# A change to a kernel

A Trainium2 kernel in raw Bass. Each change is traced through the code before it is run; then its result is given, and at the end why.

## The inputs

From the reference program:

~~~python
kernel_name = 'mk_seq_postln_d2_jaxref_r8_36e66a'
~~~

The reference program's inputs, by name, type and shape:

~~~text
L0_attn_x: float32 [4, 512, 512]
L0_attn_Wqkv: float32 [512, 384]
L0_attn_bqkv: float32 [384]
L0_attn_Wo: float32 [128, 512]
L0_attn_bo: float32 [512]
L0_ffn_gate_w: float32 [2048, 512]
L0_ffn_gate_scale: float32 [2048, 1]
L0_ffn_up_w: float32 [2048, 512]
L0_ffn_up_scale: float32 [2048, 1]
L0_ffn_down_w: float32 [512, 2048]
L0_ffn_down_scale: float32 [512, 1]
L1_attn_Wqkv: float32 [512, 384]
L1_attn_bqkv: float32 [384]
L1_attn_Wo: float32 [128, 512]
L1_attn_bo: float32 [512]
L1_ffn_w1: float32 [1376, 512]
L1_ffn_w2: float32 [1376, 512]
L1_ffn_w3: float32 [512, 1376]
~~~

## The kernel

This version passes the check below. Parts that the changes do not touch are left out, as marked.

~~~python
from contextlib import ExitStack
import numpy as np
import concourse.bass as bass
from concourse import mybir
F32 = mybir.dt.float32
F16 = mybir.dt.float16
BF16 = mybir.dt.bfloat16
F8 = mybir.dt.float8e4
I32 = mybir.dt.int32
ALU = mybir.AluOpType
ACT = mybir.ActivationFunctionType
AX = mybir.AxisListType
RMAX = bass.bass_isa.ReduceOp.max
P = 128
B, SEQ, H = 4, 512, 512
D = H // 4
KT = H // P
TT = SEQ // P
F0 = 2048
NT0 = F0 // P
F1 = 1376
NT1 = -(-F1 // P)
LASTROWS = F1 - (NT1 - 1) * P
# ... lines 24 to 26 left out
STRIPE = NT1 * P
SBLK = STRIPE // BLK
NSTR = 2 * KT * NT1 * P // STRIPE
# ... lines 30 to 37 left out
                -0.28444138169288635, -0.18477343022823334, -0.09105003625154495, 0.0,
                0.07958029955625534, 0.16093020141124725, 0.24611230194568634,
                0.33791524171829224, 0.44070982933044434, 0.5626170039176941,
                0.7229568362236023, 1.0], np.float32)
BOUNDS = (NF4[:-1] + NF4[1:]) * np.float32(0.5)
# ... lines 43 to 53 stand in the diff
def build(nc, io):
    ctx = ExitStack()
    with ctx:
        def sb(name, shape, dt=F32):
            return ctx.enter_context(nc.sbuf_tensor(name, shape, dt))
# ... lines 59 to 63 left out
        x_nat = sb("x_nat", [P, B * TT * H])
        xh = sb("xh", [P, KT, B * SEQ], F16)
        xl = sb("xl", [P, KT, B * SEQ], F16)
# ... lines 67 to 69 left out
        sring = sb("sring", [P, 2, SEQ])
        wqkv = sb("wqkv", [P, 1536])
        wo = sb("wo", [P, H])
        bo_bc = sb("bo_bc", [P, H])
        sc_bc = sb("sc_bc", [P, H])
# ... lines 75 to 80 left out
        g_sc = sb("g_sc", [P, NT0])
        u_sc = sb("u_sc", [P, NT0])
        g1_sc = sb("g1_sc", [P, NT1])
        u1_sc = sb("u1_sc", [P, NT1])
# ... lines 85 to 94 left out
        NAM = 2 * KT * NT1 * 2 + 2 * PBLK
# ... lines 96 to 103 left out
        tg = view(reg_t, 0, 4096, F16).rearrange("p (k f) -> p k f", k=KT)
        tu = view(reg_t, 4096, 4096, F16).rearrange("p (k f) -> p k f", k=KT)
        td = view(reg_t, 8192, 2048, F8).rearrange("p (k f) -> p k f", k=NT0)
        xs = view(reg_t, 10240, 2048)
        below = [view(reg_t, 10240 + 1024 * i, 1024, BF16) for i in range(2)]
        w3h = view(reg_t, 0, 2816, F16).rearrange("p (k f) -> p k f", k=NT1)
        w3l = view(reg_t, 2816, 2816, F16).rearrange("p (k f) -> p k f", k=NT1)
        hh1 = view(reg_t, 5632, 2816, F16).rearrange("p (k f) -> p k f", k=NT1)
        hl1 = view(reg_t, 8448, 2816, F16).rearrange("p (k f) -> p k f", k=NT1)
        w12h = view(reg_a, 0, 5632, F16).rearrange("p (s f) -> p s f", f=P)
        w12l = view(reg_a, 5632, 5632, F16).rearrange("p (s f) -> p s f", f=P)
# ... lines 115 to 141 left out
        bank = [ctx.enter_context(nc.psum_tensor(f"bank{i}", [P, 512], F32)) for i in range(8)]
# ... lines 143 to 145 left out
        g_ps, u_ps = bank[0:2], bank[2:4]
# ... lines 147 to 162 left out
        v_tern = sem("v_tern")
# ... lines 164 to 173 left out
        class AttnSems:
            def __init__(self, tag):
# ... lines 176 to 183 left out
                self.q_sb = sem(tag + "_q_sb")
                self.k_sb = sem(tag + "_k_sb")
                self.v_sb = sem(tag + "_v_sb")
# ... lines 187 to 192 left out
                self.y_rd = sem(tag + "_y_rd")
                self.ln = sem(tag + "_ln")
                self.xhi = sem(tag + "_xhi")
                self.xlo = sem(tag + "_xlo")
        class FfnSems:
            def __init__(self, tag):
                self.g_mm = sem(tag + "_g_mm")
                self.u_mm = sem(tag + "_u_mm")
# ... lines 201 to 203 left out
                self.silu = sem(tag + "_silu")
# ... lines 205 to 207 left out
                self.y_rd = sem(tag + "_y_rd")
                self.ln = sem(tag + "_ln")
# ... lines 210 to 212 left out
                self.xlo = sem(tag + "_xlo")
        class QuantSems:
            def __init__(self, tag):
# ... lines 216 to 222 left out
                self.tq_a = sem(tag + "_tq_a")
                self.tq_d = sem(tag + "_tq_d")
        at = [AttnSems(f"a{l}") for l in range(2)]
        ff = [FfnSems(f"f{l}") for l in range(2)]
        nf = QuantSems("nf")
# ... lines 228 to 249 left out
        def _(sp):
            sp.dma_start(wqkv[:, :].rearrange("p (k f) -> p k f", k=KT), io["wqkv"][0]).then_inc(s_w0, 16)
# ... lines 252 to 275 left out
            sp.wait_ge(at[0].y_mm, B * TT)
            sp.dma_start(wo[:, :], io["wo"][1]).then_inc(s_w1, 16)
            sp.wait_ge(at[0].xb, B * TT)
# ... lines 279 to 283 left out
            def copy_x(b):
                sp.wait_ge(ff[0].ln, b + 1)
                o = b * (TT * H)
                dst = x_nat[:, o:o + TT * H] if isinstance(b, int) else x_nat[:, bass.ds(o, TT * H)]
                sp.dma_start(dst, xs).then_inc(ff[0].xcp, 16)
# ... lines 289 to 291 left out
            sp.wait_ge(nf.rel, NB)
            load_stripe(1)
            with sp.Fori(1, B) as b:
                sp.wait_ge(nf.rel, b * (2 * NB))
                load_stripe(b * 2)
                copy_x(b - 1)
                sp.wait_ge(nf.rel, b * (2 * NB) + NB)
# ... lines 299 to 302 left out
            sp.wait_ge(nf.rel, NSTR * NB)
            load_w3(2, am3[0], s_am3[0])
            sp.wait_ge(nf.dq, NSTR)
# ... lines 306 to 310 left out
            for c in range(1, len(w3_part)):
                if c == 1:
                    sp.wait_ge(at[1].v_mm, B)
# ... lines 314 to 316 left out
            with sp.Fori(0, B) as b:
                sp.wait_ge(ff[1].ln, b + 1)
                sp.dma_start(io["out"][bass.ds(b, 1), :, :, :].rearrange("a p t f -> p (a t) f"),
                             x_nat[:, bass.ds(b * (TT * H), TT * H)].rearrange("p (t f) -> p t f", t=TT)
# ... lines 321 to 323 left out
        def _(pool):
# ... lines 325 to 333 left out
            def add_bo(l, b):
                a = at[l]
                for t in range(TT):
                    v = x_nat[:, (b * TT + t) * H:(b * TT + t + 1) * H]
# ... lines 338 to 344 left out
            def lo0(n, j):
                f = ff[0]
# ... lines 347 to 349 left out
            def norm_stripe(s):
                pool.wait_ge(s_nraw, 16 * (s + 1))
                v = nraw.rearrange("p (b c) -> p b c", c=BLK)
                r = rc[:, bass.ds(s * SBLK, SBLK)].unsqueeze(2).to_broadcast([P, SBLK, BLK])
                pool.tensor_tensor(v, v, r, ALU.mult).then_inc(nf.xn, 1)
            def add_x(b):
                f = ff[0]
                pool.wait_ge(f.y_rd, 4 * b + 4)
                for t in range(TT):
                    off = (b * TT + t) * H
                    xn = x_nat[:, bass.ds(off, H)] if not isinstance(b, int) else x_nat[:, off:off + H]
                    tile = xs[:, t * H:(t + 1) * H]
                    m = pool.tensor_tensor(tile, tile, xn, ALU.add)
                m.then_inc(f.xb, 1)
# ... lines 364 to 370 stand in the diff
                    if j == SPLIT:
                        norm_stripe(2 * b + 1)
                    if j == 1 and not first:
                        add_x(b - 1)
# ... lines 375 to 391 left out
            for b in range(B):
                pool.wait_ge(ff[0].xcp, 16 * (b + 1))
                pool.wait_ge(ff[0].xlo, 4 * (b + 1))
# ... lines 395 to 399 left out
            def body1(b, first):
                f = ff[1]
                for j in range(NT1):
                    n = b * NT1 + j
                    pool.wait_ge(f.hi, n + 1)
# ... lines 405 to 413 stand in the diff
                body1(b, False)
        @block.scalar
        def _(act):
            def load_xT(b):
# ... lines 418 to 426 left out
            def compare(m, c):
# ... lines 428 to 431 left out
                wait(act, v_tern, i - 1)
# ... lines 433 to 435 left out
            def q_evac(l, b):
                a, u = at[l], bufs[l]
                act.wait_ge(a.q_mm, b + 1)
                sc = SCALE if l == 0 else fac[:, 7:8]
                act.activation(u["qT"], q_ps[:, :], ACT.Identity, bias=bqs[:, l:l + 1], scale=sc).then_inc(a.q_sb, 1)
            def x_hi(a, kt, src, b):
                act.activation(xh[:, kt, bass.ds(b * SEQ, SEQ)] if not isinstance(b, int) else
                               xh[:, kt, b * SEQ:(b + 1) * SEQ], src[:, :], ACT.Copy, scale=XSCALE).then_inc(a.xhi, 1)
            def attention(l):
                a, u = at[l], bufs[l]
# ... lines 446 to 450 left out
                for b in range(B):
# ... lines 452 to 464 left out
                    if l == 1 and b == 0:
                        act.wait_ge(ff[0].xcp, 16 * B)
# ... lines 467 to 478 left out
                    elif l == 1:
                        last_x_hi(ff[0])
# ... lines 481 to 487 left out
            def last_x_hi(a):
                for kt in range(KT):
                    act.wait_ge(a.xt_mm, 4 * (B - 1) + kt + 1)
                    x_hi(a, kt, roll[kt], B - 1)
# ... lines 492 to 504 left out
            def w3_hi(c):
                t, half, b0, nb = w3_part[c]
                w = nb * BLK
                act.wait_ge(n3.dq, c + 1)
                if half == 0:
                    wait(act, n3.tq_mm, 8 * t)
                act.activation(n3h[:, half * STRIPE:half * STRIPE + w], nacc[:, 0:w], ACT.Copy).then_inc(n3.hi, 1)
            def w3_tq_hi(i):
                t, r, s0, ns = tq3_groups[i]
                act.wait_ge(n3.tq_mm, 2 * i + 1)
                act.activation(w3h[:, s0:s0 + ns, (2 * t + r) * P:(2 * t + r + 1) * P],
                               tq3_bank(i, 0)[:, :].bitcast(F16)[:, 0:ns * P].rearrange(
                                   "p (s f) -> p s f", f=P), ACT.Copy).then_inc(n3.tq_a, 1)
            def ffn0():
                f = ff[0]
                def tq_hi(s, j):
                    e = (j + 1) % 2
                    for i, (pb, s0, ns) in enumerate(((g_ps[e], 0, 8), (g_ps[1 - e], 8, 3))):
                        act.wait_ge(f.tq_mm, 4 * s + (1, 3)[i])
                        act.activation(w12h[:, bass.ds(s * NT1 + s0, ns), :],
                                       pb[:, :].bitcast(F16)[:, 0:ns * P].rearrange("p (s f) -> p s f", f=P),
                                       ACT.Copy).then_inc(nf.tq_a, 1)
                def body(b, first):
                    for j in range(NT0):
                        n = b * NT0 + j
                        half = int(j >= SPLIT)
                        s = 2 * b + half
                        act.wait_ge(f.g_mm, n + 1)
# ... lines 533 to 538 stand in the diff
                                act.wait_ge(nf.xn, s + 1)
                            m = s * NB + k
                            if not (first and half == 0 and k < 2):
                                act.wait_ge(nf.stt, m - 1)
                            act.activation(nrel[(k + half) % 2], nraw, ACT.Relu, scale=BIG,
                                           bias=-BIG * float(BOUNDS[k])).then_inc(nf.rel, 1)
# ... lines 545 to 552 stand in the diff
                            wait(act, f.tq_mm, 4 * sd if not (first and j == SPLIT) else 0)
                            act.activation(nhi, nacc, ACT.Copy).then_inc(nf.hi, 1)
                        if j == 2 and not first:
                            tq_hi(2 * b - 1, j)
                        if j == SPLIT + 2:
                            tq_hi(2 * b, j)
                        if j == 6 and not first:
                            for kt, pb in enumerate((g_ps[1], u_ps[1], g_ps[0], u_ps[0])):
# ... lines 561 to 565 left out
                act.wait_ge(nf.dq, NSTR)
                act.wait_ge(f.tq_mm, 4 * (NSTR - 1))
                act.activation(nhi, nacc, ACT.Copy).then_inc(nf.hi, 1)
                tq_hi(NSTR - 1, NT0 - 1)
            def ffn1():
                f = ff[1]
                def body(b, first):
                    for j in range(NT1):
                        n = b * NT1 + j
                        act.wait_ge(f.g_mm, n + 1)
                        if not first or j >= 2:
# ... lines 577 to 596 stand in the diff
                        relus_w3(3, 0, NB)
                        w3_hi(3)
                        for i in range(4, 8):
                            w3_tq_hi(i)
                body(0, True)
# ... lines 602 to 608 left out
        def _(pe):
            def operands(l, b):
                if l == 0:
                    return [(wqkv[:, :].rearrange("p (k f) -> p k f", k=KT), xT, 0)]
                wh = wq_h.rearrange("p (k f) -> p k f", k=KT)
                wl = wq_l.rearrange("p (k f) -> p k f", k=KT)
                return [(wh, xh, b * SEQ), (wh, xl, b * SEQ), (wl, xh, b * SEQ)]
            def project_qk(l, b):
                a = at[l]
                if l == 0:
                    pe.wait_ge(s_xT, 16 * (b + 1))
                else:
                    pe.wait_ge(ff[0].xlo, 4 * (b + 1))
                passes = operands(l, b)
                np_ = KT * len(passes)
                for part, (ps, mm, used) in enumerate(((q_ps, a.q_mm, a.q_sb), (k_ps, a.k_mm, a.k_sb))):
                    wait(pe, used, b)
                    i = 0
                    for kt in range(KT):
                        for w, x, c0 in passes:
                            m = pe.matmul(ps[:, :], w[:, kt, part * D:(part + 1) * D], x[:, kt, c0:c0 + SEQ],
                                          start=(i == 0), stop=(i == np_ - 1))
                            i += 1
                    m.then_inc(mm, 1)
            def project_v(l, b):
                a = at[l]
                passes = operands(l, b)
                np_ = KT * len(passes)
                wait(pe, a.v_sb, b)
                for t in range(TT):
                    i = 0
                    for kt in range(KT):
                        for w, x, c0 in passes:
                            m = pe.matmul(v_ps[:, t * D:(t + 1) * D], x[:, kt, c0 + t * P:c0 + (t + 1) * P],
# ... lines 643 to 645 left out
            def transpose_x(src, done, banks, kts):
                for kt in kts:
                    for t in range(TT):
                        m = pe.transpose(banks[kt][:, t * P:(t + 1) * P], src[:, t * H + kt * P:t * H + (kt + 1) * P],
                                         idf[:, :])
                    m.then_inc(done, 1)
            def attention(l):
                a, u = at[l], bufs[l]
                project_qk(l, 0)
                project_v(l, 0)
                for b in range(B):
                    pe.wait_ge(a.q_sb, b + 1)
                    pe.wait_ge(a.k_sb, b + 1)
                    if l == 1 and b == 0:
                        pe.wait_ge(ff[0].y_rd, 4 * B)
                    for t in range(TT):
                        wait(pe, a.y_rd, 4 * (b - 1) + t + 1)
                        pe.matmul(roll[t][:, :], u["qT"][:, t * P:(t + 1) * P], u["kT"], start=True,
# ... lines 664 to 669 stand in the diff
                        pe.matmul(misc_ps[:, 0:3], ones[:, :], asum3[:, :], start=True, stop=True).then_inc(t_misc, 1)
                    if l == 1 and b == 1:
                        pe.wait_ge(v_diag, 1)
                        pe.wait_ge(a.o_sb, b)
                        for t in range(2):
# ... lines 675 to 677 left out
                    pe.wait_ge(a.exp, 4 * b + 4)
                    for kt in range(KT):
                        for t in range(TT):
                            m = pe.transpose(roll[kt][:, t * P:(t + 1) * P], u["pr"][:, t, kt * P:(kt + 1) * P],
                                             idf[:, :])
# ... lines 683 to 688 stand in the diff
                    if l == 1 and b == 1:
                        pe.wait_ge(v_sc1, 1)
                    for kt in range(KT):
                        pe.wait_ge((a.pt_a, a.pt_d)[kt % 2], 2 * b + kt // 2 + 1)
                        m = pe.matmul(o_ps[:, :], u["v"][:, kt * D:(kt + 1) * D], u["pT"][:, kt, :],
                                      start=(kt == 0), stop=(kt == KT - 1))
                    m.then_inc(a.o_mm, 1)
                    if b >= 1:
                        pe.wait_ge(a.ln, b)
                        transpose_x(x_nat[:, (b - 1) * TT * H:b * TT * H], a.xt_mm, roll, range(KT))
                    elif l == 1:
                        pe.wait_ge(ff[0].xcp, 16 * B)
                        transpose_x(x_nat[:, (B - 1) * TT * H:B * TT * H], ff[0].xt_mm, roll, range(KT))
                    pe.wait_ge(a.o_sb, b + 1)
                    for t in range(TT):
                        if l == 1 and b == 0:
                            pe.wait_ge(ff[0].xlo, 4 * (B - 1) + t + 1)
# ... lines 706 to 711 stand in the diff
                transpose_x(x_nat[:, (B - 1) * TT * H:B * TT * H], a.xt_mm, roll, range(KT))
            def ffn0():
                f = ff[0]
                def down(n, j):
                    pe.wait_ge(f.lo, n + 1)
                    pe.ldweights(hring[:, j % 4, 0:P], tile_position=(0, 0))
                    pe.wait_ge(v_tern, 12)
                    for part, ring in enumerate((hring, lring)):
                        for t in range(TT):
                            m = pe.matmul(y_ps[t][:, :], ring[:, j % 4, t * P:(t + 1) * P], td[:, j, :],
                                          start=(j == 0 and part == 0), stop=(j == NT0 - 1 and part == 1))
                    m.then_inc(f.d_mm, 1)
                def tq(s, j, n, full):
                    e = (j + 1) % 2
                    pe.wait_ge(nf.lo, s + 1)
                    for i, (pb, src, s0, ns, used, d) in enumerate(
                            ((g_ps[e], nhi, 0, 8, f.silu, 0), (u_ps[e], nlo, 0, 8, f.h, 0),
                             (g_ps[1 - e], nhi, 8, 3, f.silu, 1), (u_ps[1 - e], nlo, 8, 3, f.h, 1))):
                        pe.wait_ge(used, n + d)
                        for k in range(ns):
                            m = pe.transpose(pb[:, :].bitcast(F16)[:, k * P:(k + 1) * P],
# ... lines 733 to 770 stand in the diff
                        if j == SPLIT + 2:
                            tq(2 * b, j, n, True)
                        if j == 6 and not first:
                            pe.wait_ge(f.ln, b)
                            for kt, (pb, used, d) in enumerate(((g_ps[1], f.silu, 0), (u_ps[1], f.h, 0),
                                                                (g_ps[0], f.silu, 1), (u_ps[0], f.h, 1))):
                                pe.wait_ge(used, n + d)
# ... lines 778 to 780 left out
                    body(b, False)
                for j in (NT0 - 2, NT0 - 1):
                    down((B - 1) * NT0 + j, j)
                tq(NSTR - 1, NT0 - 1, B * NT0 - 1, True)
# ... lines 785 to 813 stand in the diff
                            if half:
                                pe.wait_ge(f.silu, NT1)
                                pe.wait_ge(f.h, NT1)
                                transpose_w3(range(4, 8))
                            for used in (n3.tq_a, n3.tq_d):
                                pe.wait_ge(used, 4 * (half + 1))
                            down(b, half * 2 * P, 2 * P, half)
                    else:
                        pe.wait_ge(f.y_rd, 4 * b)
                        down(b, 0, H, 1)
                def down(b, c0, w, last):
                    for j in range(NT1):
                        rows = P if j < NT1 - 1 else LASTROWS
                        pe.wait_ge(f.lo, b * NT1 + j + 1)
                        for part, (hp, wp) in enumerate(((hh1, w3h), (hh1, w3l), (hl1, w3h))):
                            for t in range(TT):
                                m = pe.matmul(y_ps[t][:, c0:c0 + w], hp[0:rows, j, t * P:(t + 1) * P],
                                              wp[0:rows, j, c0:c0 + w],
                                              start=(j == 0 and part == 0), stop=(j == NT1 - 1 and part == 2))
                        if last:
                            m.then_inc(f.d_mm, 1)
                def transpose_w3(groups):
                    for i in groups:
                        t, r, s0, ns = tq3_groups[i]
                        if i % 4 == 0:
                            pe.wait_ge(n3.lo, 2 * t + 2)
                        for part, (src, used) in enumerate(((n3h, n3.tq_a), (n3l, n3.tq_d))):
                            wait(pe, used, i - 1)
                            for k in range(ns):
                                c = r * F1 + (s0 + k) * P
                                m = pe.transpose(tq3_bank(i, part)[:, :].bitcast(F16)[:, k * P:(k + 1) * P],
# ... lines 845 to 853 left out
            pe.wait_ge(nf.tq_a, 2 * NSTR)
            pe.wait_ge(nf.tq_d, 2 * NSTR)
# ... lines 856 to 859 left out
        def _(dve):
# ... lines 861 to 871 left out
            def tern(m, c):
# ... lines 873 to 876 left out
                STT(out=tern_dst(m, c), in0=raw2[n % 2], scalar=thr[:, m, 0:1], in1=below[i % 2], op0=ALU.is_ge,
                    op1=ALU.subtract, **tern_mode(m)).then_inc(v_tern, 1)
# ... lines 879 to 920 left out
            def layernorm(src, dst, done):
                ln_stats(src)
                ln_rsqrt()
                ln_apply(src, dst, done)
            def x_lo(a, kt, src, b):
                c = slice(b * SEQ, (b + 1) * SEQ) if isinstance(b, int) else bass.ds(b * SEQ, SEQ)
                STT(out=xl[:, kt, c], in0=src[:, :], scalar=XSCALE, in1=xh[:, kt, c], op0=ALU.mult,
                    op1=ALU.subtract).then_inc(a.xlo, 1)
            def attention(l):
                a, u = at[l], bufs[l]
                def k_evac(b):
                    dve.wait_ge(a.k_mm, b + 1)
                    if l == 0:
                        TS(u["kT"], k_ps[:, :], bcol[:, 0, 1:2], None, ALU.add).then_inc(a.k_sb, 1)
                    else:
                        TS(u["kT"], k_ps[:, :], fac[:, 6:7], bcol[:, 1, 1:2], ALU.mult, ALU.add).then_inc(a.k_sb, 1)
                def v_evac(b):
# ... lines 938 to 942 left out
                    if l == 0:
                        TTo(out, src, bias, ALU.add).then_inc(a.v_sb, 1)
                    else:
                        STT(out=out, in0=src, scalar=fac[:, 6:7], in1=bias, op0=ALU.mult,
                            op1=ALU.add).then_inc(a.v_sb, 1)
                def tile(b):
                    return lambda t: x_nat[:, (b * TT + t) * H:(b * TT + t + 1) * H]
                k_evac(0)
                v_evac(0)
                for b in range(B):
# ... lines 953 to 957 left out
                    if b >= 1:
                        layernorm(tile(b - 1), tile(b - 1), a.ln)
                    elif l == 1:
                        xs_tile = lambda t: xs[:, t * H:(t + 1) * H]
                        dve.wait_ge(ff[0].xb, B)
                        layernorm(xs_tile, xs_tile, ff[0].ln)
# ... lines 964 to 975 left out
                    if l == 1 and b == 0:
                        dve.wait_ge(ff[0].xcp, 16 * B)
# ... lines 978 to 985 left out
                    if b >= 1:
                        for kt in range(KT):
                            dve.wait_ge(a.xhi, 4 * (b - 1) + kt + 1)
                            x_lo(a, kt, roll[kt], b - 1)
                    elif l == 1:
                        last_x_lo(ff[0])
# ... lines 992 to 1000 left out
                    for t in range(TT):
                        dve.wait_ge(a.y_mm, 4 * b + t + 1)
                        dve.wait_ge(a.xb, 4 * b + t + 1)
                        STT(out=tile(b)(t), in0=roll[t][:, :], scalar=rinv[:, t:t + 1], in1=tile(b)(t), op0=ALU.mult,
                            op1=ALU.add).then_inc(a.y_rd, 1)
                    if l == 0 and b in (1, 2):
                        tern(b - 1, 2)
                        tern(b - 1, 3)
# ... lines 1009 to 1015 stand in the diff
                    x_lo(a, kt, roll[kt], B - 1)
            def stt(ph, k, w, slot, m):
                dve.wait_ge(ph.rel, m + 1)
                if k == 0:
# ... lines 1020 to 1028 left out
            def ffn0():
                f = ff[0]
                def nf_lo(s):
                    dve.wait_ge(nf.hi, s + 1)
                    TTo(nlo, nacc, nhi, ALU.subtract).then_inc(nf.lo, 1)
                    dve.drain()
                def tq_lo(s, j):
                    e = (j + 1) % 2
                    for i, (pb, s0, ns) in enumerate(((u_ps[e], 0, 8), (u_ps[1 - e], 8, 3))):
                        dve.wait_ge(f.tq_mm, 4 * s + (2, 4)[i])
                        dve.tensor_copy(w12l[:, bass.ds(s * NT1 + s0, ns), :],
                                        pb[:, :].bitcast(F16)[:, 0:ns * P].rearrange("p (s f) -> p s f", f=P)
                                        ).then_inc(nf.tq_d, 1)
                def tile_of(t):
                    return xs[:, t * H:(t + 1) * H]
                def scale_y(b):
                    dve.wait_ge(f.d_mm, NT0 * (b + 1))
                    for t in range(TT):
                        TTo(tile_of(t), y_ps[t][:, :], sc_bc[:, :], ALU.mult).then_inc(f.y_rd, 1)
                def body(b, first):
                    for j in range(NT0):
                        n = b * NT0 + j
                        half = int(j >= SPLIT)
                        s = 2 * b + half
                        dve.wait_ge(f.u_mm, n + 1)
                        dve.wait_ge(f.silu, n + 1)
                        STT(out=sring[:, j % 2, :], in0=u_ps[j % 2][:, :], scalar=u_sc[:, j:j + 1],
                            in1=sring[:, j % 2, :], op0=ALU.mult, op1=ALU.mult).then_inc(f.h, 1)
                        if j == SPLIT or (j == 0 and not first):
                            nf_lo(s - 1)
                        if not first:
                            if j == 1:
                                scale_y(b - 1)
                            if j == 3:
                                dve.wait_ge(f.xb, b)
                                ln_stats(tile_of)
                            if j == 4:
# ... lines 1066 to 1076 stand in the diff
                            w12_scales()
                        elif j == 10:
                            split_wqkv1()
                        share = SHARE_0 if first and half == 0 else SHARE[half]
                        k0 = sum(share[:j])
                        for k in range(k0, k0 + share[j]):
                            stt(nf, k, STRIPE, (k + half) % 2, s * NB + k)
# ... lines 1084 to 1086 left out
                        if j in (SPLIT - 1, NT0 - 1):
                            cols = am[:, bass.ds(s * SBLK, SBLK)]
                            dequant(nf, cols, SBLK)
                        if j == 2 and not first:
                            tq_lo(2 * b - 1, j)
                        if j == SPLIT + 2:
                            tq_lo(2 * b, j)
                        if j == 6 and not first:
                            for kt, pb in enumerate((g_ps[1], u_ps[1], g_ps[0], u_ps[0])):
# ... lines 1096 to 1102 left out
                tq_lo(NSTR - 1, NT0 - 1)
# ... lines 1104 to 1110 left out
            def w3_dequant(c):
                t, _, b0, nb = w3_part[c]
                k0 = 8 * SBLK + t * PBLK + b0
                dequant(n3, am[:, k0:k0 + nb], nb)
            def w3_lo(c):
                _, half, _, nb = w3_part[c]
                w, cs = nb * BLK, half * STRIPE
                dve.wait_ge(n3.hi, c + 1)
                TTo(n3l[:, cs:cs + w], nacc[:, 0:w], n3h[:, cs:cs + w], ALU.subtract).then_inc(n3.lo, 1)
                dve.drain()
            def w3_tq_lo(i):
                t, r, s0, ns = tq3_groups[i]
                dve.wait_ge(n3.tq_mm, 2 * i + 2)
                dve.tensor_copy(w3l[:, s0:s0 + ns, (2 * t + r) * P:(2 * t + r + 1) * P],
                                tq3_bank(i, 1)[:, :].bitcast(F16)[:, 0:ns * P].rearrange(
                                    "p (s f) -> p s f", f=P)).then_inc(n3.tq_d, 1)
            def ffn1():
                f = ff[1]
                def out_view(v):
                    return v.rearrange("q (t p r) -> q t r p", t=2, r=2)
                def residual(b):
                    dve.wait_ge(f.d_mm, NT1 * (b + 1))
                    off0 = b * (TT * H)
                    def xv(t):
                        o = off0 + t * H
                        return x_nat[:, o:o + H] if isinstance(o, int) else x_nat[:, bass.ds(o, H)]
                    for t in range(TT):
                        tmp = ytmp[:, t * H:(t + 1) * H]
                        TTo(tmp, y_ps[t][:, :], sc_bc[:, :], ALU.mult).then_inc(f.y_rd, 1)
                    dve.drain()
                    for t in range(TT):
                        tmp = ytmp[:, t * H:(t + 1) * H].rearrange("q (t r p) -> q t r p", t=2, r=2)
                        TTo(out_view(xv(t)), tmp, out_view(xv(t)), ALU.add)
                    dve.drain()
                    layernorm(xv, xv, f.ln)
                    dve.drain()
                def body(b, first):
                    for j in range(NT1):
                        n = b * NT1 + j
                        dve.wait_ge(f.u_mm, n + 1)
                        dve.wait_ge(f.silu, n + 1)
# ... lines 1152 to 1171 stand in the diff
                        steps_w3(3, 0, NB)
                        w3_dequant(3)
                        w3_lo(3)
                        for i in range(4, 8):
                            w3_tq_lo(i)
# ... lines 1177 to 1180 left out
            def split_wqkv1():
# ... lines 1182 to 1184 left out
                dve.wait_ge(at[0].v_mm, B)
# ... lines 1186 to 1193 left out
            def block_scales(c0, nr, nb, r0):
                v, n = am[:, c0:c0 + nr * nb], nr * nb
                TS(rc[:, c0:c0 + n], v, 1e-38, None, ALU.max)
# ... lines 1197 to 1199 left out
                dve.reciprocal(rc[:, c0:c0 + n], rc[:, c0:c0 + n])
# ... lines 1201 to 1204 left out
            def w12_scales():
                block_scales(0, 2 * NT1, 8, 0)
                TTo(tmp16[:, 0:NT1], rp2[:, 0:NT1], rp2[:, NT1:2 * NT1], ALU.mult)
                dve.drain()
                dve.tensor_reduce(fac[:, 8:9], tmp16[:, 0:NT1], AX.X, ALU.max).then_inc(v_init, 1)
                dve.drain()
            def w3_scales():
# ... lines 1212 to 1218 left out
                block_scales(8 * SBLK, 2, PBLK, 2 * NT1)
# ... lines 1220 to 1223 left out
                TS(g1_sc[:, :], rp2[:, 0:NT1], 2.0 ** -(WBITS + XS_BITS), None, ALU.mult)
                TS(u1_sc[:, :], rp2[:, NT1:2 * NT1], 2.0 ** -(WBITS + XS_BITS), fac[:, 11:12], ALU.mult, ALU.mult)
# ... lines 1226 to 1240 left out
            TTo(tmp16[:, 0:NT0], g_sc[:, :], u_sc[:, :], ALU.mult)
            dve.drain()
            dve.tensor_reduce(fac[:, 0:1], tmp16[:, 0:NT0], AX.X, ALU.max, apply_absolute_value=True
# ... lines 1244 to 1251 left out
            dve.drain()
            attention(0)
            ffn0()
            dve.memset(n3h[:, PAIR:NATW], 0.0)
# ... lines 1256 to 1262 stand in the diff
    import numpy as _np
    import concourse.bacc as _bacc
    from concourse import mybir as _mybir
    from concourse.bass_utils import run_bass_kernel_spmd as _run
    inp = {k: _np.asarray(v) for k, v in inputs.items()}
    c = _np.ascontiguousarray
    x = inp["L0_attn_x"].reshape(B * SEQ, H)
    pad = ((0, NT1 * P - F1), (0, 0))
    def nat_tiles(w):
        t = _np.pad(w, pad).reshape(NT1, P, H).transpose(1, 0, 2).reshape(P, 4, STRIPE)
        return t.transpose(1, 0, 2)
    arrays = {
        "x_nat_in": c(x.reshape(B, TT, P, H).transpose(0, 2, 1, 3)),
        "x_T_in": c(x.reshape(B, SEQ, KT, P).transpose(0, 3, 2, 1)),
        "wqkv0_in": c(inp["L0_attn_Wqkv"].reshape(KT, P, 3 * D).transpose(1, 0, 2)),
        "wqkv1_in": c(inp["L1_attn_Wqkv"].reshape(KT, P, 3 * D).transpose(1, 0, 2).reshape(P, -1)),
# ... lines 1279 to 1282 left out
        "gsc_in": c(inp["L0_ffn_gate_scale"].reshape(NT0, P).T),
        "usc_in": c(inp["L0_ffn_up_scale"].reshape(NT0, P).T),
        "dsc_in": c(inp["L0_ffn_down_scale"].reshape(1, H)),
        "gate_T_in": c(inp["L0_ffn_gate_w"].T.reshape(KT, P, F0)),
        "up_T_in": c(inp["L0_ffn_up_w"].T.reshape(KT, P, F0)),
        "down_T_in": c(inp["L0_ffn_down_w"].T.reshape(KT, KT, P, H).transpose(0, 2, 1, 3)),
# ... lines 1289 to 1294 left out
    out = nc.dram_tensor("out", (B, P, TT, H), F32, kind="ExternalOutput").ap()
    def rows(v):
        return v.unsqueeze(0).to_broadcast([P, v.shape[0]])
    io = {
# ... lines 1299 to 1303 left out
        "tern": [[ap["gate_T_in"][k] for k in range(KT)], [ap["up_T_in"][k] for k in range(KT)],
                 [ap["down_T_in"][k] for k in range(KT)]],
# ... lines 1306 to 1310 left out
    return c(got.transpose(0, 2, 1, 3)).reshape(B, SEQ, H)
~~~

## The check

Each version is built for the chip and then run in the instruction-level simulator with its race detector on. The run must end, and the outputs must be finite and agree with the reference within bounds. A version can fail by a data race, a semaphore race, a deadlock, NaN or inf, wrong values, a read of memory that it has not written, or a refusal by the build. The simulator fills memory that was never written with NaN and refuses most reads of bytes that still belong to an earlier tile.

## Change 1, to the kernel above

~~~diff
--- before.py
+++ after.py
@@ -43,11 +43,11 @@
 STEPS = NF4[1:] - NF4[:-1]
 NB = len(BOUNDS)
 BIG = 2.0 ** 60
-SHARE_0 = [0, 0, 0, 1, 2, 3, 3, 3, 3]
+SHARE_0 = [0, 0, 0, 0, 1, 3, 3, 4, 4]
 SHARE = [[0, 1, 2, 1, 2, 2, 1, 3, 3, 0, 0, 0, 0, 0, 0, 0], [0, 0, 0, 0, 0, 0, 0, 0, 0, 0, 2, 2, 3, 3, 3, 2]]
 SPLIT = 9
 SHARE_A = [(0, 2), (2, 3), (2, 3), (0, 3)]
-SHARE_F = [[3, 3, 3, 3, 3, 0, 0, 0, 0, 0, 0], [0, 0, 0, 0, 0, 2, 3, 3, 2, 2, 3]]
+SHARE_F = [[0, 0, 2, 3, 3, 3, 4, 0, 0, 0, 0], [0, 0, 0, 0, 0, 0, 0, 2, 3, 3, 3]]
 def relus_by(share, j):
     n = sum(share[:j + 1])
     return min(NB, n + 1) if n else 0
@@ -364,7 +364,7 @@
             def body(b, first):
                 for j in range(NT0):
                     lo0(b * NT0 + j, j)
-                    if j == (2 if first else 0):
+                    if j == (3 if first else 0):
                         if first:
                             pool.wait_ge(v_rc, 1)
                         norm_stripe(2 * b)
@@ -405,9 +405,9 @@
                     pool.tensor_tensor(hl1[:, j, :], sring[:, j % 2, :],
                                        hh1[:, j, :], ALU.subtract).then_inc(f.lo, 1)
                     if first:
-                        if j == 0:
+                        if j == 2:
                             norm_w3(2)
-                        if j == 6:
+                        if j == 8:
                             norm_w3(3)
             body1(0, True)
             with pool.Fori(1, B) as b:
@@ -533,6 +533,8 @@
                         wait(act, f.lo, n - 1 if not first or j >= 2 else 0)
                         act.activation(sring[:, j % 2, :], g_ps[j % 2][:, :], ACT.Silu,
                                        scale=g_sc[:, j:j + 1]).then_inc(f.silu, 1)
+                        if first and j == 3:
+                            last_x_hi(at[0])
                         share = SHARE_0 if first and half == 0 else SHARE[half]
                         for k in range(sum(share[:j]), sum(share[:j + 1])):
                             if k == 0:
@@ -545,8 +547,6 @@
                         act.wait_ge(f.h, n + 1)
                         wait(act, f.d_mm, n - 3 if not first or j >= 4 else 0)
                         act.activation(hring[:, j % 4, :], sring[:, j % 2, :], ACT.Copy).then_inc(f.hi, 1)
-                        if first and j == 1:
-                            last_x_hi(at[0])
                         if j == SPLIT or (j == 0 and not first):
                             sd = s - 1
                             act.wait_ge(nf.dq, sd + 1)
@@ -577,20 +577,22 @@
                             act.wait_ge(f.lo, n - 1 if j else n)
                         act.activation(sring[:, j % 2, :], g_ps[j % 2][:, :], ACT.Silu,
                                        scale=g1_sc[:, j:j + 1]).then_inc(f.silu, 1)
+                        if first and j == 3:
+                            last_x_hi(at[1])
                         act.wait_ge(f.h, n + 1)
                         act.activation(hh1[:, j, :], sring[:, j % 2, :], ACT.Copy).then_inc(f.hi, 1)
-                        if first and j == 1:
-                            last_x_hi(at[1])
                         if first:
-                            if j in (0, 5):
-                                w3_hi(j // 5)
+                            if j in (2, 7):
+                                w3_hi((j - 2) // 5)
                             for c in (1, 2):
                                 k0, k1 = relus_by(SHARE_F[c - 1], j - 1), relus_by(SHARE_F[c - 1], j)
                                 relus_w3(c, k0, k1 - k0)
-                            if j in (8, 9):
-                                w3_tq_hi(2 * (j - 8))
-                                w3_tq_hi(2 * (j - 8) + 1)
+                            if j == 10:
+                                w3_tq_hi(0)
+                                w3_tq_hi(1)
                     if first:
+                        w3_tq_hi(2)
+                        w3_tq_hi(3)
                         k0 = relus_by(SHARE_F[1], NT1 - 1)
                         relus_w3(2, k0, NB - k0)
                         w3_hi(2)
@@ -664,6 +666,8 @@
                                   stop=True).then_inc(a.s_mm, 1)
                     if b + 1 < B:
                         project_qk(l, b + 1)
+                    else:
+                        ffn_ahead(l, 0)
                     if l == 0 and b == 1:
                         pe.wait_ge(v_misc, 1)
                         pe.wait_ge(a.o_sb, b)
@@ -683,6 +687,8 @@
                         m.then_inc(a.t_mm, 1)
                     if b + 1 < B:
                         project_v(l, b + 1)
+                    else:
+                        ffn_ahead(l, 1)
                     wait(pe, a.o_sb, b)
                     if l == 0 and b == 1:
                         pe.wait_ge(v_misc, 2)
@@ -706,6 +712,53 @@
                         wait(pe, a.xlo, 4 * (b - 1) + t + 1)
                         pe.matmul(roll[t][:, :], u["oT"][:, t * P:(t + 1) * P], wo[:, :], start=True,
                                   stop=True).then_inc(a.y_mm, 1)
+            def gate_up0(b, j, first, parts=(0, 1)):
+                f, n, c0 = ff[0], b * NT0 + j, b * SEQ
+                for k in parts:
+                    ps, w, mm, used, tqs = ((g_ps[j % 2], tg, f.g_mm, f.silu, nf.tq_a),
+                                            (u_ps[j % 2], tu, f.u_mm, f.h, nf.tq_d))[k]
+                    if not first or j >= 2:
+                        pe.wait_ge(used, n - 1)
+                    if j in (SPLIT + 3, SPLIT + 4):
+                        pe.wait_ge(tqs, 2 * (2 * b) + j - SPLIT - 2)
+                    if j in (3, 4) and not first:
+                        pe.wait_ge(tqs, 2 * (2 * b - 1) + j - 2)
+                    if j in (7, 8) and not first:
+                        pe.wait_ge(f.xlo, 4 * (b - 1) + 2 * (j - 7) + k + 1)
+                    i = 0
+                    for kt in range(KT):
+                        for x in (xh, xl):
+                            xv = x[:, kt, bass.ds(c0, SEQ)] if not first else x[:, kt, 0:SEQ]
+                            m = pe.matmul(ps[:, :], w[:, kt, j * P:(j + 1) * P], xv,
+                                          start=(i == 0), stop=(i == 2 * KT - 1))
+                            i += 1
+                    m.then_inc(mm, 1)
+            def gate_up1(b, j, first, parts=(0, 1)):
+                f, n, c0 = ff[1], b * NT1 + j, b * SEQ
+                for part in parts:
+                    ps, s0, mm, used = ((g_ps[j % 2], 0, f.g_mm, f.silu),
+                                        (u_ps[j % 2], KT * NT1, f.u_mm, f.h))[part]
+                    if not first or j >= 2:
+                        pe.wait_ge(used, n - 1 if j else n)
+                    i = 0
+                    for kt in range(KT):
+                        for w, x in ((w12h, xh), (w12h, xl), (w12l, xh)):
+                            xv = x[:, kt, bass.ds(c0, SEQ)] if not first else x[:, kt, 0:SEQ]
+                            m = pe.matmul(ps[:, :], w[:, s0 + KT * j + kt, :], xv,
+                                          start=(i == 0), stop=(i == 3 * KT - 1))
+                            i += 1
+                    m.then_inc(mm, 1)
+            def ffn_ahead(l, j):
+                if j == 0:
+                    pe.wait_ge(at[l].xlo, 4)
+                    if l == 0:
+                        pe.wait_ge(v_tern, 8)
+                    pe.wait_ge(at[l].q_sb, B)
+                    pe.wait_ge(at[l].v_sb, B)
+                    (gate_up0, gate_up1)[l](0, 0, True)
+                else:
+                    pe.wait_ge(at[l].k_sb, B)
+                    (gate_up0, gate_up1)[l](0, 1, True, (0,))
             def last_transpose_x(a, y_rd):
                 pe.wait_ge(y_rd, 4 * B)
                 pe.wait_ge(a.ln, B)
@@ -733,38 +786,23 @@
                                              src[:, (s0 + k) * P:(s0 + k + 1) * P], idh[:, :])
                         m.then_inc(f.tq_mm, 1)
                 def body(b, first):
-                    c0 = b * SEQ
                     for j in range(NT0):
                         n = b * NT0 + j
-                        if j == 0:
+                        if j == 0 and not first:
                             pe.wait_ge(at[0].xlo, 4 * (b + 1))
-                            pe.wait_ge(v_tern, 8)
-                        for ps, w, mm, used, tqs, k in ((g_ps[j % 2], tg, f.g_mm, f.silu, nf.tq_a, 0),
-                                                        (u_ps[j % 2], tu, f.u_mm, f.h, nf.tq_d, 1)):
-                            if not first or j >= 2:
-                                pe.wait_ge(used, n - 1)
-                            if j in (SPLIT + 3, SPLIT + 4):
-                                pe.wait_ge(tqs, 2 * (2 * b) + j - SPLIT - 2)
-                            if j in (3, 4) and not first:
-                                pe.wait_ge(tqs, 2 * (2 * b - 1) + j - 2)
-                            if j in (7, 8) and not first:
-                                pe.wait_ge(f.xlo, 4 * (b - 1) + 2 * (j - 7) + k + 1)
-                            i = 0
-                            for kt in range(KT):
-                                for x in (xh, xl):
-                                    xv = x[:, kt, bass.ds(c0, SEQ)] if not first else x[:, kt, 0:SEQ]
-                                    m = pe.matmul(ps[:, :], w[:, kt, j * P:(j + 1) * P], xv,
-                                                  start=(i == 0), stop=(i == 2 * KT - 1))
-                                    i += 1
-                            m.then_inc(mm, 1)
-                        if first and j == 1:
+                        if not (first and j < 2):
+                            gate_up0(b, j, first)
+                        elif j == 1:
+                            gate_up0(b, j, first, (1,))
+                        if first and j == 3:
                             last_transpose_x(at[0], at[0].y_rd)
-                        if j >= 2 or not first:
+                        if first and j == 4:
+                            pe.wait_ge(at[0].xlo, 4 * B)
+                            down(0, 0)
+                            down(1, 1)
+                        if j >= 4 or not first:
                             if j == 2:
-                                if first:
-                                    pe.wait_ge(at[0].xlo, 4 * B)
-                                else:
-                                    pe.wait_ge(f.y_rd, 4 * b)
+                                pe.wait_ge(f.y_rd, 4 * b)
                             down(n - 2, (j - 2) % NT0)
                         if j == 2 and not first:
                             tq(2 * b - 1, j, n, True)
@@ -785,29 +823,20 @@
             def ffn1():
                 f = ff[1]
                 def body(b, first):
-                    c0 = b * SEQ
                     for j in range(NT1):
                         n = b * NT1 + j
-                        if j == 0:
+                        if j == 0 and not first:
                             pe.wait_ge(at[1].xlo, 4 * (b + 1))
-                        for ps, s0, mm, used in ((g_ps[j % 2], 0, f.g_mm, f.silu),
-                                                 (u_ps[j % 2], KT * NT1, f.u_mm, f.h)):
-                            if not first or j >= 2:
-                                pe.wait_ge(used, n - 1 if j else n)
-                            i = 0
-                            for kt in range(KT):
-                                for w, x in ((w12h, xh), (w12h, xl), (w12l, xh)):
-                                    xv = x[:, kt, bass.ds(c0, SEQ)] if not first else x[:, kt, 0:SEQ]
-                                    m = pe.matmul(ps[:, :], w[:, s0 + KT * j + kt, :], xv,
-                                                  start=(i == 0), stop=(i == 3 * KT - 1))
-                                    i += 1
-                            m.then_inc(mm, 1)
-                        if first and j == 1:
+                        if not (first and j < 2):
+                            gate_up1(b, j, first)
+                        elif j == 1:
+                            gate_up1(b, j, first, (1,))
+                        if first and j == 3:
                             last_transpose_x(at[1], at[1].y_rd)
-                        if first and j == 7:
+                        if first and j == 9:
                             pe.wait_ge(at[1].xlo, 4 * B)
                             transpose_w3((0, 1))
-                        if first and j == 8:
+                        if first and j == 10:
                             transpose_w3((2, 3))
                     if first:
                         for half in range(2):
@@ -1009,7 +1038,10 @@
                         for m, c in (((0, 0), (0, 1)), ((0, 2), (0, 3), (1, 0)))[b - 1]:
                             absmax(m, c)
                     dve.drain()
-                layernorm(tile(B - 1), tile(B - 1), a.ln)
+            def last_layernorm(l):
+                def tile(t):
+                    return x_nat[:, ((B - 1) * TT + t) * H:((B - 1) * TT + t + 1) * H]
+                layernorm(tile, tile, at[l].ln)
             def last_x_lo(a):
                 for kt in range(KT):
                     dve.wait_ge(a.xhi, 4 * (B - 1) + kt + 1)
@@ -1066,11 +1098,13 @@
                                 ln_rsqrt()
                             if j == 5:
                                 ln_apply(tile_of, tile_of, f.ln)
-                        elif j == 0:
+                        elif j == 1:
+                            last_layernorm(0)
+                        elif j == 2:
+                            last_x_lo(at[0])
                             tern(2, 2)
                             tern(2, 3)
-                        elif j == 1:
-                            last_x_lo(at[0])
+                        elif j == 3:
                             for c in range(1, 4):
                                 absmax(1, c)
                             dve.drain()
@@ -1152,20 +1186,25 @@
                         STT(out=sring[:, j % 2, :], in0=u_ps[j % 2][:, :], scalar=u1_sc[:, j:j + 1],
                             in1=sring[:, j % 2, :], op0=ALU.mult, op1=ALU.mult).then_inc(f.h, 1)
                         if first and j == 1:
+                            last_layernorm(1)
+                            w3_dequant(0)
+                        if first and j == 2:
                             last_x_lo(at[1])
                         if j == 1 and not first:
                             residual(b - 1)
                         if first:
-                            if j in (0, 5):
-                                w3_lo(j // 5)
+                            if j in (2, 7):
+                                w3_lo((j - 2) // 5)
                             for c in (1, 2):
                                 steps_w3(c, sum(SHARE_F[c - 1][:j]), SHARE_F[c - 1][j])
-                            if j == 4:
+                            if j == 6:
                                 w3_dequant(1)
-                            if j in (8, 9):
-                                w3_tq_lo(2 * (j - 8))
-                                w3_tq_lo(2 * (j - 8) + 1)
+                            if j == 10:
+                                w3_tq_lo(0)
+                                w3_tq_lo(1)
                     if first:
+                        w3_tq_lo(2)
+                        w3_tq_lo(3)
                         steps_w3(2, sum(SHARE_F[1]), NB - sum(SHARE_F[1]))
                         w3_dequant(2)
                         w3_lo(2)
@@ -1256,7 +1295,6 @@
             dve.memset(n3l[:, PAIR:NATW], 0.0)
             dve.drain()
             attention(1)
-            w3_dequant(0)
             ffn1()
     return nc
 def kernel(**inputs):
~~~

### Trace

1. The hunks, in order.
- Constants: `SHARE_0` and both rows of `SHARE_F` start later. `SHARE_0` sums to 15, `SHARE_F[0]` to 2+3+3+3+4 = 15, `SHARE_F[1]` to 11.
- Pool: first `norm_stripe` at j=3 instead of 2; `norm_w3(2)` and `norm_w3(3)` at j=2 and 8.
- ACT ffn0: `last_x_hi(at[0])` at j=3, right after the Silu.
- ACT ffn1: `last_x_hi(at[1])` at j=3 after the Silu; `w3_hi` at j=2 and 7; `w3_tq_hi` at j=10 and after the loop.
- PE attention: `ffn_ahead(l, 0)` and `ffn_ahead(l, 1)` in iteration B-1, writing `g_ps[0]`, `u_ps[0]`, then `g_ps[1]`.
- PE: `gate_up0`, `gate_up1` factored out; `last_transpose_x` at j=3; downs 0 and 1 at j=4 in ffn0; `transpose_w3` at j=9 and 10 in ffn1.
- DVE: `last_layernorm(l)` at j=1 of the FFN, `last_x_lo` at j=2, terns (2,2) and (2,3) at j=2, absmax and w12 scales at j=3. In ffn1, `w3_dequant(0)` moves to j=1, `w3_lo` to j=2 and 7, `w3_tq_lo` to j=10 and the tail.

2. PE running ahead: do the gate and up matmuls overwrite attention's banks too early? `g_ps, u_ps = bank[0:2], bank[2:4]`, so `ffn_ahead(l, 0)` writes banks 0 and 2, after waiting for `q_sb` and `v_sb` at B = 4. `ffn_ahead(l, 1)` writes bank 1 after `k_sb` at 4. Bank 3 waits until j=1 of the FFN, after `pe.wait_ge(a.o_sb, b + 1)` with b=3. The assignment of q, k, v and o to banks is left out, but these waits agree with q, k, v, o on 0, 1, 2, 3.

Operands: batch 0 of `xh` and `xl` is covered by `at[l].xlo` at 4, since each `x_lo` first waited on `xhi`. For l=0, `v_tern` at 8 covers gate and up: DVE runs `tern(b-1, 2)` and `tern(b-1, 3)` at the end of b=1 and b=2, before PE's b=3 scores, which need `y_rd` of b=2. For l=1, `w12h` and `w12l` were finished under `pe.wait_ge(nf.tq_a, 2 * NSTR)` and its `tq_d` twin. No fault is printed here.

3. ffn0, first trips: DVE at j=2 waits in `last_x_lo(at[0])` for `xhi` 13, which ACT raises at its j=3. Can ACT reach j=3 while DVE is held there? `f.h` reached 3 before `last_x_lo`. ACT j=2 needs `g_mm` 3, `lo` 1 and `h` 3; `SHARE_0[2]` = 0, so it issues no relu. ACT j=3 needs `g_mm` 4 and `lo` 2. PE's j=3 needs silu 2 and h 2, both met. `last_transpose_x` needs `y_rd` 16 and `ln` 4; the latter comes from DVE j=1. So ACT runs `last_x_hi`, and DVE goes on.

PE j=4: `gate_up0` needs silu 3 and h 3, then `xlo` 16, then `down(0, 0)` with `v_tern` 12, given by DVE's j=2 terns. ACT's `hi` at j=4 needs `d_mm` 1, which that down raises. The relu at ACT j=4 needs `xn` 1. Pool waits `v_rc` at its j=3, where DVE has moved `w12_scales`. This closes.

4. ffn0 relus: j=5 has k=1,2,3. k=3 waits `nf.stt` 2, which DVE raises in its own j=5 after h(5), and of ACT's j=5 work h(5) needs only the Silu issued before the relus. j=7 with four relus follows the same pattern. No cycle.

5. Last layernorm on DVE: does it see finished residual tiles? The y STT instructions end with `dve.drain()` inside the b loop, and PE transposes only after `a.ln` reaches B. This closes.

6. ffn1, first trips, is the same shape as step 3 but with different ACT work at j=2. DVE:
 - j=1: h(1), `last_layernorm(1)`, `w3_dequant(0)`.
 - j=2: h(2), then `last_x_lo(at[1])`, which waits `at[1].xhi` at 13, then `w3_lo(0)`, then `steps_w3(1, 0, 2)`.
 
 ACT:
 - j=2: Silu, `hi` after h 3, `w3_hi(0)` after `n3.dq` 1 (met by DVE j=1), then relus.
 - j=3: Silu, `last_x_hi(at[1])`.

7. How many relus does ACT issue at j=2? `relus_by(SHARE_F[0], 2)` has n = 0+0+2 = 2 and returns min(15, 3) = 3. `relus_by(SHARE_F[0], 1)` returns 0. So `relus_w3(1, 0, 3)` issues k=0, 1, 2.

Is relu k=2 free to run? It needs a result slot. The body of `relus_w3` is left out. The printed sibling in ffn0 writes `nrel[(k + half) % 2]` and waits `nf.stt` at m-1, so relu k must wait for the step of k-2. With the same two slots here, relu k=2 needs step k=0 of chunk 1. On DVE that step belongs to `steps_w3(1, 0, 2)` at j=2, placed after `last_x_lo(at[1])`.

8. The cycle: DVE j=2 sits in `dve.wait_ge(a.xhi, 4 * (B - 1) + kt + 1)`, which is 13. That increment comes only from ACT's `last_x_hi(at[1])` at j=3. ACT sits at j=2 on relu k=2, waiting for DVE's step k=0. The Trainium skill states that ACT and DVE queues are strict FIFO, so neither can go past its wait. PE makes the transposes at its j=3 without trouble (silu 2, h 2), but nobody consumes them.

Does the old order avoid this? There ACT ran `last_x_hi` at j=1 before that trip's relus. Its four relus at j=0 met three DVE steps with no `x_lo` between. At j=1 DVE's `x_lo` needed only `x_hi`, ahead of the relus. The new code puts three relus ahead of `x_hi`, while the steps freeing the third slot stand behind `x_lo`.

With three slots the cycle would vanish. The one-ahead form of `relus_by` (n + 1) fits two slots exactly: the extra relu prepares the next step, and its slot is freed within the trip.

9. Later ffn1 places. At j=7, ACT's `w3_hi(1)` waits `n3.dq` 2 from DVE j=6, and DVE's `w3_lo(1)` then precedes its two steps, with nothing held by ACT's later trips. At j=9 PE transposes groups 0 and 1 after `xlo` 16 and `n3.lo` 2. At j=10 groups 2 and 3 wait tq counts 1 and 2, given by the j=10 `w3_tq_hi(0)`, `w3_tq_hi(1)` and their DVE twins. The evacuations of groups 2 and 3 follow in the tail. These close.

10. Weighing: banks, operands and ffn0 close on printed waits, apart from the hidden bank map. The ffn1 wait loop of step 8 is met on every schedule if the w3 relus share the two-slot discipline seen in ffn0; only the unseen body of `relus_w3` leaves room for a pass. The expected failure is ACT and DVE waiting on each other at j=2 of the first ffn1 batch.

Verdict before the run: it deadlocks (chance of passing: 24 in 100).

### Result

The version deadlocked.

~~~text
DeadlockException: Deadlock detected!
simulate(): machine quiescent with 55 timeline(s) still parked — deadlock:
  core 0 I-1446: parked on SemWait { wait: SyncWait { sync_type: semaphore, id: 214, ant_name: Some("n3_stt"), wait_mode: sem_ge_imm, wait_value: Some(16), wait_reg: None }, receive_overhead_ns: 8 }
  core 0 I-187: parked on SemWait { wait: SyncWait { sync_type: semaphore, id: 213, ant_name: Some("n3_rel"), wait_mode: sem_ge_imm, wait_value: Some(30), wait_reg: None }, receive_overhead_ns: 0 }
  core 0 I-3933: parked on SemWait { wait: SyncWait { sync_type: semaphore, id: 193, ant_name: Some("f1_silu"), wait_mode: sem_ge_imm, wait_value: Some(4), wait_reg: None }, receive_overhead_ns: 29 }
~~~

## Trying a fix

Step 8 found this fault: `n3_stt` 16 is ACT's wait at relu m = 15 + 2 = 17, and `f1_silu` 4 is PE's at j=5. The `n3_rel` 30 waiter is likely SP's. DVE's `last_x_lo(at[1])` must follow the j=2 steps; j=3 matches `last_x_hi`.

~~~diff
--- before.py
+++ after.py
@@ -1189,5 +1189,5 @@
                             last_layernorm(1)
                             w3_dequant(0)
-                        if first and j == 2:
+                        if first and j == 3:
                             last_x_lo(at[1])
                         if j == 1 and not first:
~~~

DVE's j=2 steps now raise `n3_stt` to 17, so ACT's relu 17 runs and ACT reaches its j=3 Silu and `last_x_hi`. DVE raises h 4 before its moved `last_x_lo`, and the j=3 steps follow it. PE's `xlo` 16 wait stands only at j=9. The later relus and transposes close on printed waits. The risk is a race or a slip in the reordered w3 tail, which the deadlock kept from running. Chance of passing: 85 in 100.

The patched version passed the check.

The passing run bears out the cycle and the cure: the j=2 steps now stand ahead of `last_x_lo(at[1])`. It was not run on a chip. "Must follow" is too strong: a j=2 share of 1 would issue two relus and no third. "Only at j=9" holds for the first batch; `at[1].xlo, 4 * (b + 1)` also waits for 16 at b=3. That the later relus "close on printed waits" was more than the print shows: the bodies of `relus_w3`, `steps_w3` and `norm_w3` are left out, so that part rested on the passing run. The patch gives up x_lo's place in trip 2.

## Why change 1 failed

The deciding rule comes from the code's waits, together with the Trainium skill's strict FIFO for ACT and DVE: a wait must not stand ahead of the work that its own release depends on. Before the change, `last_x_hi` and `last_x_lo` shared a trip of `ffn1`, and each stood ahead of that trip's relus or steps. By this rule a chip would hang too (not run).

The trace in hindsight. Steps 7 and 8 decided it. The message bears out their guess about the left-out `relus_w3`.

Step 2 has one false order, "before PE's b=3 scores, which need `y_rd` of b=2". The `y_rd` increments precede `tern(b-1, 2)` and `tern(b-1, 3)` in DVE's program, so those scores may start before the terns. What protects the read is `pe.wait_ge(v_tern, 8)` in `ffn_ahead` itself.

The bank map in step 2 rested on left-out lines. The patched version keeps that layout and passed the check, which shows only that the simulator found no fault in it.

To carry over. When work shares between two in-order engines are moved to other trips, compare the producer's slot waits in each trip with every other cross-engine wait that the consumer meets before the step freeing that slot.
